# A change to a kernel

A Trainium2 kernel in raw Bass for eight cores. Each change is traced through the code before it is run; then its result is given, and at the end why.

## The inputs

From the reference program:

~~~python
kernel_name = 'mk_adj_resnorm_d1_adj_r2_9a4e15'
_drawn_inputs = setup_inputs
def setup_inputs(seed: int=0):
    np.random.seed(seed)
    _w = jnp.asarray
    def _rec_inputs():
        import jax
        import jax.numpy as jnp
        _gk = jax.random.key(seed)
        x = 7.22e-05 + 1 * jax.random.normal(jax.random.fold_in(_gk, 1), (128, 128, 512), jnp.float32)
        _a = jax.random.bernoulli(jax.random.fold_in(_gk, 2), 0.03125, (128, 128, 128))
        _a = jnp.logical_or(_a, jnp.eye(128, dtype=bool))
        adj = _a.astype(jnp.int32)
        return (x, adj)
    x, adj = _rec_inputs()
    def _L0_gnn_setup():
        import jax, jax.numpy as jnp
        import numpy as np
        import math
        D_MODEL = 512
        N_HEADS = 16
        D_HEAD = D_MODEL // N_HEADS
        B, S = (4, 1024)
        key = jax.random.key(seed)
        ks = jax.random.split(key, 10)
        x = jax.random.normal(ks[0], (B, S, D_MODEL), dtype=jnp.float32)
        mask = jax.random.randint(ks[1], (B, S, S), 0, 2, dtype=jnp.int32)
        eye = jnp.eye(S, dtype=jnp.int32)[None]
        mask = jnp.maximum(mask, eye)
        std = 1.0 / math.sqrt(D_MODEL)
        Wq = jax.random.normal(ks[2], (D_MODEL, D_MODEL), dtype=jnp.float32) * std
        Wk = jax.random.normal(ks[3], (D_MODEL, D_MODEL), dtype=jnp.float32) * std
        Wv = jax.random.normal(ks[4], (D_MODEL, D_MODEL), dtype=jnp.float32) * std
        Wo = jax.random.normal(ks[5], (D_MODEL, D_MODEL), dtype=jnp.float32) * std
        bq = jnp.zeros((D_MODEL,), dtype=jnp.float32)
        bk = jnp.zeros((D_MODEL,), dtype=jnp.float32)
        bv = jnp.zeros((D_MODEL,), dtype=jnp.float32)
        bo = jnp.zeros((D_MODEL,), dtype=jnp.float32)
        return {'x': x, 'mask': mask, 'Wq': Wq, 'bq': bq, 'Wk': Wk, 'bk': bk, 'Wv': Wv, 'bv': bv, 'Wo': Wo, 'bo': bo}
    _L0_gnn_all = _L0_gnn_setup()
    _L0_gnn_in = {k: v for k, v in _L0_gnn_all.items() if k in ('Wq', 'bq', 'Wk', 'bk', 'Wv', 'bv', 'Wo', 'bo')}
    del _L0_gnn_all
    return {'x': x, 'adj': adj, 'L0_gnn_Wq': _L0_gnn_in['Wq'], 'L0_gnn_bq': _L0_gnn_in['bq'], 'L0_gnn_Wk': _L0_gnn_in['Wk'], 'L0_gnn_bk': _L0_gnn_in['bk'], 'L0_gnn_Wv': _L0_gnn_in['Wv'], 'L0_gnn_bv': _L0_gnn_in['bv'], 'L0_gnn_Wo': _L0_gnn_in['Wo'], 'L0_gnn_bo': _L0_gnn_in['bo']}
def setup_inputs(seed=0):
    import zlib
    import numpy as np
    out = dict(_drawn_inputs(seed))
    spreads = {'L0_gnn_bq': (0.0, 0.1),
     'L0_gnn_bk': (0.0, 0.1),
     'L0_gnn_bv': (0.0, 0.1),
     'L0_gnn_bo': (0.0, 0.1)}
    factors = {}
    for name, (base, spread) in spreads.items():
        noise = np.random.default_rng([zlib.crc32(name.encode()), seed]).standard_normal(out[name].shape)
        drawn = base * np.exp(spread * noise) if base else spread * noise
        out[name] = jnp.asarray(drawn.astype(out[name].dtype))
    for name, factor in factors.items():
        out[name] = (out[name] * factor).astype(out[name].dtype)
    return out
~~~

## The kernel

This version passes the check below.

~~~python
from contextlib import ExitStack
import concourse.bass as bass
import numpy as np
from concourse import mybir
ALU = mybir.AluOpType
ACT = mybir.ActivationFunctionType
F32 = mybir.dt.float32
F32R = mybir.dt.float32r
I32 = mybir.dt.int32
AX_X = mybir.AxisListType.X
NCORES = 8
P = 128
GB = 4
DH = 32
MASKED = -3.0e38
EPS = 1e-5
def gnn_attention(nc, xT, x, adj, Wk, Wq, Wv, Wo, bkqv, bo, out):
    NB, S, D = x.shape
    KC = D // P
    H = D // DH
    HC = H // KC
    TOK = GB * S
    NG = NB // GB
    SCALE = float(DH) ** -0.5
    assert S == P and KC == GB == HC == 4 and NB % GB == 0 and NG >= 2 and NG % 2 == 0
    NU = NG * KC
    K, Q, V, O = range(4)
    A, B = range(2)
    ROW_SLOTS = 8
    V_SLOTS = 7
    OT_SLOTS = 6
    LAST = NU - 1
    FINAL = NB - GB
    WARM_UP = 10
    with ExitStack() as ctx:
        def sb(name, shape, dt=F32):
            return ctx.enter_context(nc.sbuf_tensor(name, shape, dt))
        def bank(name, shape):
            return ctx.enter_context(nc.psum_tensor(name, shape, F32))
        def sem(name):
            return ctx.enter_context(nc.semaphore(name))
        w_hi = [sb(f"w{w}_hi", [P, KC, D], F32R) for w in "kqvo"]
        w_lo = [sb(f"w{w}_lo", [P, KC, D], F32R) for w in "kqvo"]
        x_raw = sb("x_raw", [P, 2, TOK])
        w_raw = sb("w_raw", [P, D])
        xT_hi = [sb(f"xT_hi{i}", [P, KC, TOK], F32R) for i in range(2)]
        xT_lo = [sb(f"xT_lo{i}", [P, KC, TOK], F32R) for i in range(2)]
        k_all = sb("k_all", [P, 2, TOK])
        q_all = sb("q_all", [P, 2, TOK])
        v = sb("v", [P, V_SLOTS, D])
        probs = [sb(f"probs{i}", [P, H, S]) for i in range(2)]
        probsT = sb("probsT", [P, H, S])
        oT_hi = sb("oT_hi", [P, OT_SLOTS, TOK], F32R)
        oT_lo = sb("oT_lo", [P, OT_SLOTS, TOK], F32R)
        rows = sb("rows", [P, ROW_SLOTS, D])
        adj_in = sb("adj_in", [P, GB, S], I32)
        mask_add = sb("mask_add", [P, 2, GB, S])
        ident = sb("ident", [P, P])
        ident_r = sb("ident_r", [P, P], F32R)
        bias_cols = sb("bias_cols", [P, 3 * KC])
        bo_all = sb("bo_all", [P, D])
        neg_max = sb("neg_max", [P, 2, H])
        exp_sum = sb("exp_sum", [P, 2, H])
        inv_sum = sb("inv_sum", [P, 2, H])
        moments = sb("moments", [P, GB, 6])
        mean_var = sb("mean_var", [P, GB, 2])
        var_eps = sb("var_eps", [P, GB])
        rstd = sb("rstd", [P, GB])
        shift = sb("shift", [P, GB])
        minus_mean = sb("minus_mean", [P, GB])
        minus_half = sb("minus_half", [P, 2])
        eps = sb("eps", [P, 2])
        scores = bank("scores", [P, HC, GB * S])
        pT_bank = [bank(f"pT_bank{i}", [P, HC * S]) for i in range(2)]
        kq_bank = bank("kq_bank", [P, TOK])
        oy_bank = bank("oy_bank", [P, TOK])
        x_loaded = [[sem(f"x{i}_loaded{c}") for c in range(KC)] for i in range(2)]
        w_loaded = [[sem(f"w{w}_loaded{i}") for i in range(KC)] for w in "kqvo"]
        biases_loaded, bo_loaded = sem("biases_loaded"), sem("bo_loaded")
        adj_loaded = [sem(f"adj_loaded{i}") for i in range(GB)]
        rows_loaded = [sem(f"rows_loaded{i}") for i in range(ROW_SLOTS)]
        rows_stored = [sem(f"rows_stored{i}") for i in range(ROW_SLOTS)]
        cleared, ident_ready = sem("cleared"), sem("ident_ready")
        w_hi_ready = [sem(f"w{w}_hi_ready") for w in "kqvo"]
        w_lo_ready = [sem(f"w{w}_lo_ready") for w in "kqvo"]
        xT_hi_ready = sem("xT_hi_ready")
        xT_lo_first, xT_lo_ready = sem("xT_lo_first"), sem("xT_lo_ready")
        k_done, k_ready = sem("k_done"), sem("k_ready")
        q_done, q_ready = sem("q_done"), sem("q_ready")
        scores_done, masked, max_ready = sem("scores_done"), sem("masked"), sem("max_ready")
        exp_ready, inv_ready, probs_ready = sem("exp_ready"), sem("inv_ready"), sem("probs_ready")
        pT_done, pT_ready = sem("pT_done"), sem("pT_ready")
        mask_ready, v_done, v_ready = sem("mask_ready"), sem("v_done"), sem("v_ready")
        o_done, o_hi_ready, o_lo_ready = sem("o_done"), sem("o_hi_ready"), sem("o_lo_ready")
        y_done, bo_added, y_added = sem("y_done"), sem("bo_added"), sem("y_added")
        moments_ready, mean_ready = sem("moments_ready"), sem("mean_ready")
        var_ready, rstd_ready, normed = sem("var_ready"), sem("rstd_ready"), sem("normed")
        rows_hi_ready, rows_lo_ready = sem("rows_hi_ready"), sem("rows_lo_ready")
        minus_ready, shift_ready, final_normed = sem("minus_ready"), sem("shift_ready"), sem("final_normed")
        def w_staged(w, i):
            if w == V:
                return probs[1][:, HC * i:HC * (i + 1), :].rearrange("p h k -> p (h k)")
            if w < V and i < 2:
                return probs[0][:, HC * (2 * i + w):HC * (2 * i + w + 1), :].rearrange("p h k -> p (h k)")
            if w < V:
                return rows[:, GB, :] if (w, i) == (Q, 3) else v[:, GB + 2 * (i - 2) + w, :]
            return (rows[:, GB + 1, :], x_raw[:, 0, :], x_raw[:, 1, :], w_raw[:])[i]
        def bias(w, c):
            return bias_cols[:, KC * w + c:KC * w + c + 1]
        def x_staged(g, c):
            if g == 0:
                return probsT[:, HC * c:HC * (c + 1), :].rearrange("p h q -> p (h q)")
            return rows[:, c, :] if g == 1 else x_raw[:, c % 2, :]
        def v_batch(u, slot):
            r = u % KC
            if u < 2:
                b = 2 * u + slot
            elif r == 3:
                b = u + 2 + slot
            elif (r, slot) in ((0, A), (2, B)):
                b = u + 3 - r // 2
            else:
                return None
            return b if b < NB else None
        def o_batch(u, slot):
            r = u % KC
            if u >= KC and (r == 1 or (r, slot) in ((0, B), (2, A))):
                return u - 4 + (r == 2 or (r, slot) == (1, B))
            return None
        def o_batches(u):
            return [o_batch(u, slot) for slot in (A, B) if o_batch(u, slot) is not None]
        def o_bank(b, slot=None):
            if b < FINAL - 1:
                return pT_bank[slot][:]
            return (oy_bank[:], kq_bank[:])[b - FINAL + 1] if b <= FINAL else scores[:, b - FINAL - 1, :]
        def oT_cells(u):
            return oT_hi[:, u % OT_SLOTS, :], oT_lo[:, u % OT_SLOTS, :]
        def row_parts(b):
            return xT_hi[NG % 2][:, b - FINAL, :], xT_lo[NG % 2][:, b - FINAL, :]
        def ot_bank(u, half=None):
            if half == 1:
                return scores[:, HC - 1, :]
            return kq_bank[:] if 0 < u < LAST - 1 else oy_bank[:]
        def ot_cols(half):
            return slice(0, TOK) if half is None else slice(half * TOK // 2, (half + 1) * TOK // 2)
        def qk_bank(u, which):
            return oy_bank if which == Q else kq_bank
        def row_slot(b):
            return b % ROW_SLOTS
        def row_uses(b):
            return b // ROW_SLOTS + 1
        def row_cells(b):
            return rows[:, row_slot(b), :]
        def heads(i):
            return slice(HC * i, HC * (i + 1))
        def upto(eng, semaphore, count):
            if count > 0:
                eng.wait_ge(semaphore, count)
        def splits_x(u):
            g, r = u // KC + 1, u % KC
            if not 2 <= g < NG or r > 1:
                return []
            return [(g, 2 * r), (g, 2 * r + 1)]
        block = ctx.enter_context(nc.Block())
        @block.sync
        def _(sp):
            def load_x(g, c):
                if g == 2 and c < 2:
                    sp.wait_ge(w_lo_ready[O], c + 2)
                elif g >= 2:
                    sp.wait_ge(xT_lo_ready, KC * (g - 2) + c - 1)
                sp.dma_start(x_staged(g, c), xT[g, c]).then_inc(x_loaded[g % 2][c], 16)
            def load_weight(w, dram, i):
                sp.dma_start(w_staged(w, i), dram[i]).then_inc(w_loaded[w][i], 16)
            def load_adj(b):
                upto(sp, mask_ready, b - GB + 1)
                sp.dma_start(adj_in[:, b % GB, :], adj[b]).then_inc(adj_loaded[b % GB], 16)
            def load_rows(b):
                if b < GB:
                    sp.wait_ge(xT_lo_first, KC + b + 1)
                elif b < GB + 2:
                    sp.wait_ge(*((w_lo_ready[Q], KC) if b == GB else (w_lo_ready[O], 1)))
                upto(sp, rows_stored[row_slot(b)], 16 * (row_uses(b) - 1))
                sp.dma_start(row_cells(b), x[b]).then_inc(rows_loaded[row_slot(b)], 16)
            def store(b):
                if FINAL <= b < NB - 1:
                    sp.wait_ge(final_normed, b - FINAL + 1)
                else:
                    sp.wait_ge(normed, min(b, FINAL) + 1)
                sp.dma_start(out[b], row_cells(b)).then_inc(rows_stored[row_slot(b)], 16)
            load_weight(K, Wk, 0)
            for c in range(KC):
                load_x(0, c)
            load_weight(Q, Wq, 0)
            load_weight(K, Wk, 1)
            load_weight(Q, Wq, 1)
            sp.dma_start(bias_cols[:], bkqv).then_inc(biases_loaded, 16)
            for b in range(GB):
                load_adj(b)
            for i in range(KC):
                load_weight(V, Wv, i)
            load_weight(K, Wk, 2)
            load_weight(Q, Wq, 2)
            load_weight(K, Wk, 3)
            load_weight(Q, Wq, 3)
            for c in range(KC):
                load_x(1, c)
            for i in range(KC):
                load_weight(O, Wo, i)
            for b in range(GB, 2 * GB):
                load_adj(b)
            sp.dma_start(bo_all[:], bo.partition_broadcast(P)).then_inc(bo_loaded, 16)
            for b in range(GB):
                load_rows(b)
            load_x(2, 0)
            load_x(2, 1)
            for u in range(3, NU):
                if u >= KC and u + 4 < NB:
                    load_adj(u + 4)
                for b in o_batches(u - 1):
                    store(b)
                for g, c in splits_x(u):
                    if c < 2:
                        load_x(g, c + 2)
                    elif g + 1 < NG:
                        load_x(g + 1, c - 2)
                if u + 1 < FINAL:
                    load_rows(u + 1)
                elif u + 1 == FINAL:
                    for b in range(FINAL, NB):
                        load_rows(b)
            for b in range(FINAL, NB):
                store(b)
            for slot in range(ROW_SLOTS):
                sp.wait_ge(rows_stored[slot], 16 * len(range(slot, NB, ROW_SLOTS)))
        @block.gpsimd
        def _(pool):
            def w_low(w, i):
                pool.wait_ge(w_hi_ready[w], i + 1)
                nc.gpsimd.tensor_tensor(w_lo[w][:, i, :], w_staged(w, i), w_hi[w][:, i, :].bitcast(F32),
                                        ALU.subtract).then_inc(w_lo_ready[w], 1)
            def xT_low(g, c):
                pool.wait_ge(xT_hi_ready, KC * g + c + 1)
                nc.gpsimd.tensor_tensor(xT_lo[g % 2][:, c, :], x_staged(g, c),
                                        xT_hi[g % 2][:, c, :].bitcast(F32),
                                        ALU.subtract).then_inc(xT_lo_ready, 1)
            def mask(b):
                g, i = divmod(b, GB)
                pool.wait_ge(adj_loaded[i], 16 * (g + 1))
                upto(pool, masked, KC * KC * (g - 1))
                nc.gpsimd.tensor_scalar(mask_add[:, g % 2, i, :], adj_in[:, i, :], 0.0, MASKED,
                                        ALU.is_equal, ALU.mult).then_inc(mask_ready, 1)
            def add_bo(b):
                if b == 0:
                    pool.wait_ge(bo_loaded, 16)
                pool.wait_ge(rows_loaded[row_slot(b)], 16 * row_uses(b))
                nc.gpsimd.tensor_tensor(row_cells(b), row_cells(b), bo_all[:],
                                        ALU.add).then_inc(bo_added, 1)
            def inverse_deviation(b):
                cell = slice(b % GB, b % GB + 1)
                pool.wait_ge(mean_ready, b + 1)
                nc.gpsimd.tensor_tensor(var_eps[:, cell], mean_var[:, b % GB, 1:2], eps[:, :1],
                                        ALU.add).then_inc(var_ready, 1)
                pool.wait_ge(var_ready, b + 1)
                nc.gpsimd.tensor_tensor(rstd[:, cell], var_eps[:, cell], minus_half[:, :1],
                                        ALU.pow).then_inc(rstd_ready, 1)
            def final_scales(b):
                two = slice(b % GB, b % GB + 2)
                pool.wait_ge(mean_ready, b + 2)
                nc.gpsimd.tensor_tensor(var_eps[:, two], mean_var[:, two, 1], eps[:],
                                        ALU.add).then_inc(var_ready, 2)
                nc.gpsimd.tensor_scalar(minus_mean[:, two], mean_var[:, two, 0], -1.0, None,
                                        ALU.mult).then_inc(minus_ready, 1)
                pool.wait_ge(var_ready, b + 2)
                nc.gpsimd.tensor_tensor(rstd[:, two], var_eps[:, two], minus_half[:],
                                        ALU.pow).then_inc(rstd_ready, 2)
                pool.wait_ge(minus_ready, (b - FINAL) // 2 + 1)
                pool.wait_ge(rstd_ready, b + 2)
                nc.gpsimd.tensor_tensor(shift[:, two], minus_mean[:, two], rstd[:, two],
                                        ALU.mult).then_inc(shift_ready, 2)
            nc.gpsimd.memset(ident[:], 0.0).then_inc(cleared, 1)
            pool.wait_ge(cleared, 1)
            nc.gpsimd.affine_select(out=ident[:], in_=ident[:], compare_op=ALU.not_equal, fill=1.0, base=0,
                                    pattern=[[-1, P]], channel_multiplier=1).then_inc(ident_ready, 1)
            pool.wait_ge(ident_ready, 1)
            nc.gpsimd.tensor_copy(ident_r[:], ident[:]).then_inc(ident_ready, 1)
            nc.gpsimd.memset(minus_half[:], -0.5).then_inc(cleared, 1)
            nc.gpsimd.memset(eps[:], EPS).then_inc(cleared, 1)
            for b in range(GB):
                mask(b)
            pool.wait_ge(cleared, 3)
            for u in range(1, NU):
                for b in o_batches(u - 1):
                    inverse_deviation(b)
                if u == 2:
                    for i in range(KC):
                        w_low(O, i)
                if u < KC:
                    mask(u + GB - 1)
                if u == KC - 1:
                    mask(u + GB)
                if u >= KC and u + 4 < NB:
                    mask(u + 4)
                for g, c in splits_x(u):
                    xT_low(g, c)
                for b in o_batches(u + 1) if u < FINAL else ():
                    add_bo(b)
                if u == FINAL:
                    for b in range(FINAL - 3, NB):
                        add_bo(b)
            final_scales(FINAL)
            final_scales(FINAL + 2)
        @block.scalar
        def _(act):
            def w_high(w, i):
                act.wait_ge(w_loaded[w][i], 16)
                nc.scalar.activation(w_hi[w][:, i, :], w_staged(w, i), ACT.Copy).then_inc(w_hi_ready[w], 1)
            def xT_high(g, c):
                act.wait_ge(x_loaded[g % 2][c], 16 * (g // 2 + 1))
                upto(act, q_done, KC * (g - 1))
                nc.scalar.activation(xT_hi[g % 2][:, c, :], x_staged(g, c), ACT.Copy).then_inc(xT_hi_ready, 1)
            def k_out(u):
                c = u % KC
                act.wait_ge(k_done, u + 1)
                upto(act, scores_done, u - 1)
                nc.scalar.activation(k_all[:, u % 2, :], kq_bank[:],
                                     ACT.Identity, bias=bias(K, c)).then_inc(k_ready, 1)
            def exps(u, i):
                two = u % 2
                act.wait_ge(max_ready, GB * u + i + 1)
                for h in range(HC * i, HC * (i + 1)):
                    last = nc.scalar.activation(probs[two][:, h, :], probs[two][:, h, :], ACT.Exp,
                                                bias=neg_max[:, two, h:h + 1],
                                                accum_out=exp_sum[:, two, h:h + 1])
                last.then_inc(exp_ready, 1)
            def probsT_out(u, i):
                act.wait_ge(pT_done, GB * u + i + 1)
                if u == 0:
                    act.wait_ge(xT_lo_first, KC)
                upto(act, o_done, u)
                nc.scalar.activation(probsT[:, heads(i), :].rearrange("p h q -> p (h q)"), pT_bank[i % 2][:],
                                     ACT.Copy).then_inc(pT_ready, 1)
            def oT_high(u, half=None):
                cols = ot_cols(half)
                act.wait_ge(o_done, u + 1 + (half or 0))
                upto(act, y_done, GB * ((u - OT_SLOTS) // KC + 1))
                nc.scalar.activation(oT_cells(u)[0][:, cols], ot_bank(u, half)[:, cols], ACT.Identity,
                                     bias=bias(V, u % KC)).then_inc(o_hi_ready, 1)
            def rows_high(b):
                act.wait_ge(bo_added, b + 1)
                act.wait_ge(q_done, FINAL)
                nc.scalar.activation(row_parts(b)[0], row_cells(b), ACT.Copy).then_inc(rows_hi_ready, 1)
            def final_result(b):
                cell = slice(b % GB, b % GB + 1)
                act.wait_ge(rows_lo_ready, b - FINAL + 1)
                act.wait_ge(shift_ready, b - FINAL + 1)
                nc.scalar.activation(row_cells(b), o_bank(b), ACT.Identity, bias=shift[:, cell],
                                     scale=rstd[:, cell]).then_inc(final_normed, 1)
            w_high(K, 0)
            for c in range(KC):
                xT_high(0, c)
            w_high(Q, 0)
            w_high(K, 1)
            w_high(Q, 1)
            act.wait_ge(biases_loaded, 16)
            k_out(0)
            w_high(V, 0)
            w_high(V, 1)
            w_high(V, 2)
            k_out(1)
            w_high(V, 3)
            w_high(K, 2)
            w_high(Q, 2)
            w_high(K, 3)
            for i in range(GB):
                exps(0, i)
            w_high(Q, 3)
            k_out(2)
            for i in range(GB):
                probsT_out(0, i)
            for i in range(GB):
                exps(1, i)
                xT_high(1, i)
            k_out(3)
            oT_high(0)
            for u in range(2, LAST):
                for g, c in splits_x(u):
                    xT_high(g, c)
                if u == FINAL + 1:
                    for b in range(FINAL, NB):
                        rows_high(b)
                if u > 2:
                    k_out(u + 1)
                for i in range(GB):
                    probsT_out(u - 1, i)
                if u < LAST - 1:
                    oT_high(u - 1)
                exps(u, 0)
                exps(u, 1)
                if u == LAST - 1:
                    oT_high(u - 1)
                exps(u, 2)
                exps(u, 3)
                if u == 2:
                    for i in range(KC):
                        w_high(O, i)
            probsT_out(LAST - 1, 0)
            probsT_out(LAST - 1, 1)
            exps(LAST, 0)
            probsT_out(LAST - 1, 2)
            probsT_out(LAST - 1, 3)
            exps(LAST, 1)
            oT_high(LAST - 1)
            exps(LAST, 2)
            exps(LAST, 3)
            for i in range(GB):
                probsT_out(LAST, i)
            oT_high(LAST, 0)
            oT_high(LAST, 1)
            for b in range(FINAL, NB - 1):
                final_result(b)
        @block.vector
        def _(dve):
            def w_low(w, i):
                dve.wait_ge(w_hi_ready[w], i + 1)
                nc.vector.tensor_tensor(w_lo[w][:, i, :], w_staged(w, i), w_hi[w][:, i, :].bitcast(F32),
                                        ALU.subtract).then_inc(w_lo_ready[w], 1)
            def xT_low(g, c):
                dve.wait_ge(xT_hi_ready, KC * g + c + 1)
                nc.vector.tensor_tensor(xT_lo[g % 2][:, c, :], x_staged(g, c),
                                        xT_hi[g % 2][:, c, :].bitcast(F32),
                                        ALU.subtract).then_inc(xT_lo_first, 1)
            def q_out(u):
                c = u % KC
                dve.wait_ge(q_done, u + 1)
                upto(dve, scores_done, u - 1)
                nc.vector.tensor_scalar(q_all[:, u % 2, :], qk_bank(u, Q)[:], bias(Q, c), SCALE,
                                        ALU.add, ALU.mult).then_inc(q_ready, 1)
            def masked_scores(u, i):
                g = u // KC
                if u % KC == 0:
                    dve.wait_ge(mask_ready, GB * g + i + 1)
                dve.wait_ge(scores_done, u + 1)
                if (u, i) == (0, 0):
                    dve.wait_ge(w_lo_ready[K], 2)
                    dve.wait_ge(w_lo_ready[Q], 2)
                if (u, i) == (1, 0):
                    dve.wait_ge(w_lo_ready[V], KC)
                upto(dve, pT_done, GB * (u - 2) + i + 1)
                nc.vector.tensor_tensor(probs[u % 2][:, heads(i), :],
                                        scores[:, :, i * S:(i + 1) * S],
                                        mask_add[:, g % 2, i, :].unsqueeze(1).broadcast_to([P, HC, S]),
                                        ALU.add).then_inc(masked, 1)
            def maxima(u, i):
                two = u % 2
                dve.wait_ge(masked, GB * u + i + 1)
                nc.vector.tensor_reduce(neg_max[:, two, heads(i)], probs[two][:, heads(i), :], axis=AX_X,
                                        op=ALU.max, negate=True).then_inc(max_ready, 1)
            def masked_maxima(u, i):
                masked_scores(u, i)
                masked_scores(u, i + 1)
                maxima(u, i)
                maxima(u, i + 1)
            def normalise(u, i):
                two = u % 2
                dve.wait_ge(exp_ready, GB * u + i + 1)
                nc.vector.reciprocal(inv_sum[:, two, heads(i)], exp_sum[:, two, heads(i)]).then_inc(inv_ready, 1)
                dve.wait_ge(inv_ready, GB * u + i + 1)
                nc.vector.tensor_tensor(probs[two][:, heads(i), :], probs[two][:, heads(i), :],
                                        inv_sum[:, two, heads(i)].unsqueeze(2).broadcast_to([P, HC, S]),
                                        ALU.mult).then_inc(probs_ready, 1)
            def oT_low(u, half=None):
                cols = ot_cols(half)
                dve.wait_ge(o_hi_ready, u + 1 + (half or 0))
                hi, lo = oT_cells(u)
                nc.vector.scalar_tensor_tensor(lo[:, cols], ot_bank(u, half)[:, cols], bias(V, u % KC),
                                               hi[:, cols].bitcast(F32), ALU.add,
                                               ALU.subtract).then_inc(o_lo_ready, 1)
            def v_out(b, slot):
                dve.wait_ge(v_done, b + 1)
                upto(dve, o_done, KC * ((b - V_SLOTS) // GB + 1))
                if b in (GB, GB + 2):
                    dve.wait_ge(w_lo_ready[K], 3 + (b - GB) // 2)
                if b == GB + 1:
                    dve.wait_ge(w_lo_ready[Q], 3)
                nc.vector.tensor_copy(v[:, b % V_SLOTS, :], pT_bank[slot][:]).then_inc(v_ready, 1)
            def residual(b, slot=None):
                dve.wait_ge(y_done, b + 1)
                dve.wait_ge(bo_added, b + 1)
                nc.vector.tensor_tensor(row_cells(b), o_bank(b, slot), row_cells(b),
                                        ALU.add).then_inc(y_added, 1)
            def rows_low(b):
                dve.wait_ge(rows_hi_ready, b - FINAL + 1)
                hi, lo = row_parts(b)
                nc.vector.tensor_tensor(lo, row_cells(b), hi.bitcast(F32),
                                        ALU.subtract).then_inc(rows_lo_ready, 1)
            def moments_of(b):
                if b < FINAL:
                    dve.wait_ge(y_added, b + 1)
                    nc.vector.bn_stats(moments[:, b % GB, :], row_cells(b)).then_inc(moments_ready, 1)
                else:
                    dve.wait_ge(y_done, b + 1)
                    nc.vector.bn_stats(moments[:, b % GB, :], o_bank(b)).then_inc(moments_ready, 1)
            def mean_and_variance(b):
                dve.wait_ge(moments_ready, b + 1)
                nc.vector.bn_aggr(mean_var[:, b % GB, :], moments[:, b % GB, :]).then_inc(mean_ready, 1)
            def result(b):
                cell = b % GB
                dve.wait_ge(rstd_ready, b + 1)
                nc.vector.tensor_scalar(row_cells(b), row_cells(b) if b < FINAL else o_bank(b), mean_var[:, cell, 0:1],
                                        rstd[:, cell:cell + 1], ALU.subtract, ALU.mult).then_inc(normed, 1)
            def evict(u, slot):
                if v_batch(u, slot) is not None:
                    v_out(v_batch(u, slot), slot)
                if o_batch(u, slot) is not None:
                    residual(o_batch(u, slot), slot)
            w_low(K, 0)
            for c in range(KC):
                xT_low(0, c)
            w_low(Q, 0)
            w_low(K, 1)
            w_low(Q, 1)
            dve.wait_ge(biases_loaded, 16)
            q_out(0)
            for i in range(KC):
                w_low(V, i)
            masked_maxima(0, 0)
            masked_maxima(0, 2)
            w_low(K, 2)
            q_out(1)
            normalise(0, 0)
            evict(0, A)
            normalise(0, 1)
            w_low(Q, 2)
            normalise(0, 2)
            evict(0, B)
            normalise(0, 3)
            w_low(K, 3)
            masked_maxima(1, 0)
            masked_maxima(1, 2)
            q_out(2)
            normalise(1, 0)
            evict(1, A)
            normalise(1, 1)
            w_low(Q, 3)
            normalise(1, 2)
            evict(1, B)
            normalise(1, 3)
            for c in range(KC):
                xT_low(1, c)
            oT_low(0)
            for u in range(2, LAST):
                for b in o_batches(u - 1):
                    moments_of(b)
                    mean_and_variance(b)
                for b in o_batches(u - 1):
                    result(b)
                if u == FINAL + 1:
                    for b in range(FINAL, NB):
                        rows_low(b)
                if u < LAST - 1:
                    q_out(u + 1)
                    masked_maxima(u, 0)
                    oT_low(u - 1)
                    masked_maxima(u, 2)
                    normalise(u, 0)
                    evict(u, A)
                    normalise(u, 1)
                    evict(u, B)
                    normalise(u, 2)
                    normalise(u, 3)
            masked_maxima(LAST - 1, 0)
            masked_maxima(LAST - 1, 2)
            q_out(LAST)
            oT_low(LAST - 2)
            normalise(LAST - 1, 0)
            normalise(LAST - 1, 1)
            masked_scores(LAST, 0)
            masked_scores(LAST, 1)
            maxima(LAST, 0)
            residual(FINAL - 1)
            maxima(LAST, 1)
            normalise(LAST - 1, 2)
            normalise(LAST - 1, 3)
            masked_maxima(LAST, 2)
            moments_of(FINAL - 1)
            mean_and_variance(FINAL - 1)
            oT_low(LAST - 1)
            normalise(LAST, 0)
            result(FINAL - 1)
            normalise(LAST, 1)
            normalise(LAST, 2)
            normalise(LAST, 3)
            oT_low(LAST, 0)
            oT_low(LAST, 1)
            for b in range(FINAL, NB):
                moments_of(b)
                mean_and_variance(b)
            result(NB - 1)
        @block.tensor
        def _(pe):
            def three_passes(dst, left, right, ready=None, chunks=range(KC)):
                for c in chunks:
                    if ready is not None:
                        ready(c)
                    for a, b in ((0, 0), (0, 1), (1, 0)):
                        last = nc.tensor.matmul(dst, left[a](c), right[b](c), start=(c == 0 and a == b),
                                                stop=(c == KC - 1 and a == 1))
                return last
            def x_ready(g, c):
                if g < 2:
                    pe.wait_ge(xT_lo_first, KC * g + c + 1)
                else:
                    pe.wait_ge(xT_lo_ready, KC * (g - 2) + c + 1)
            def project(u, which, done, chunks=range(KC)):
                g, m = divmod(u, KC)
                def ready(c):
                    if u < KC:
                        pe.wait_ge(w_lo_ready[which], m + 1)
                    x_ready(g, c)
                last = three_passes(qk_bank(u, which)[:],
                                    [lambda c: w_hi[which][:, m, P * c:P * (c + 1)],
                                     lambda c: w_lo[which][:, m, P * c:P * (c + 1)]],
                                    [lambda c: xT_hi[g % 2][:, c, :], lambda c: xT_lo[g % 2][:, c, :]],
                                    ready if m == 0 or g == 0 else None, chunks)
                if KC - 1 in chunks:
                    last.then_inc(done, 1)
            def k_of(u):
                upto(pe, k_ready, u)
                if u >= 4:
                    pe.wait_ge(o_lo_ready, u - 2)
                project(u, K, k_done)
            def q_of(u):
                upto(pe, q_ready, u)
                if u == 3:
                    pe.wait_ge(o_lo_ready, 1)
                project(u, Q, q_done)
            def v_of(b, u, slot):
                g, cols = b // GB, slice(b % GB * S, (b % GB + 1) * S)
                upto(pe, pT_ready, GB * (u - 1) + 3 + slot)
                def ready(c):
                    if b == 0:
                        pe.wait_ge(w_lo_ready[V], c + 1)
                    x_ready(g, c)
                three_passes(pT_bank[slot][:],
                             [lambda c: xT_hi[g % 2][:, c, cols], lambda c: xT_lo[g % 2][:, c, cols]],
                             [lambda c: w_hi[V][:, c, :], lambda c: w_lo[V][:, c, :]],
                             ready if b % GB == 0 else None).then_inc(v_done, 1)
            def scores_of(u):
                pe.wait_ge(k_ready, u + 1)
                pe.wait_ge(q_ready, u + 1)
                upto(pe, masked, GB * u)
                for i in range(GB):
                    cols = slice(i * S, (i + 1) * S)
                    for j in range(HC):
                        head = slice(DH * j, DH * (j + 1))
                        last = nc.tensor.matmul(scores[:, j, cols], q_all[head, u % 2, cols], k_all[head, u % 2, cols],
                                                start=True, stop=True, tile_position=(DH * j, 0))
                last.then_inc(scores_done, 1)
            def probs_transposed(u, i):
                pe.wait_ge(probs_ready, GB * u + i + 1)
                if i >= 2:
                    pe.wait_ge(pT_ready, GB * u + i - 1)
                elif v_batch(u, i) is not None:
                    pe.wait_ge(v_ready, v_batch(u, i) + 1)
                elif u < LAST - 1 and o_batch(u, i) is not None:
                    pe.wait_ge(y_added, o_batch(u, i) + 1)
                else:
                    upto(pe, pT_ready, GB * (u - 1) + 3 + i)
                for j in range(HC):
                    last = nc.tensor.transpose(pT_bank[i % 2][:, j * S:(j + 1) * S],
                                               probs[u % 2][:, HC * i + j, :], ident[:])
                last.then_inc(pT_done, 1)
            def attention_out(u, half=None):
                g, c = divmod(u, KC)
                pe.wait_ge(v_ready, GB * (g + 1))
                if u == 0:
                    pe.wait_ge(q_ready, 3)
                else:
                    pe.wait_ge(o_lo_ready, u)
                    pe.wait_ge(k_ready, min(u + 3, NU))
                if u == LAST - 1:
                    pe.wait_ge(y_added, FINAL)
                for i in range(GB) if half is None else (2 * half, 2 * half + 1):
                    pe.wait_ge(pT_ready, GB * u + i + 1)
                    for j in range(HC):
                        h = HC * c + j
                        last = nc.tensor.matmul(ot_bank(u, half)[DH * j:DH * (j + 1), i * S:(i + 1) * S],
                                                v[:, (GB * g + i) % V_SLOTS, DH * h:DH * (h + 1)],
                                                probsT[:, HC * i + j, :],
                                                start=True, stop=True, tile_position=(0, DH * j))
                last.then_inc(o_done, 1)
            def output_projection(b, slot=None, chunks=range(KC)):
                g, cols = b // GB, slice(b % GB * S, (b % GB + 1) * S)
                def ready(c):
                    if b == 0:
                        pe.wait_ge(w_lo_ready[O], c + 1)
                    pe.wait_ge(o_lo_ready, KC * g + c + 1 + (b >= NB - GB // 2 and c == KC - 1))
                last = three_passes(o_bank(b, slot),
                                    [lambda c: oT_cells(KC * g + c)[0][:, cols],
                                     lambda c: oT_cells(KC * g + c)[1][:, cols]],
                                    [lambda c: w_hi[O][:, c, :], lambda c: w_lo[O][:, c, :]],
                                    ready if b % GB == 0 or b >= FINAL else None, chunks)
                if KC - 1 in chunks:
                    last.then_inc(y_done, 1)
            def fill(u, slot):
                if v_batch(u, slot) is not None:
                    v_of(v_batch(u, slot), u, slot)
                if o_batch(u, slot) is not None:
                    upto(pe, pT_ready, GB * (u - 1) + 3 + slot)
                    output_projection(o_batch(u, slot), slot)
            def keep_clock(count):
                for _ in range(count):
                    nc.tensor.matmul(scores[:, 0, :P], ident[:], ident[:], start=True, stop=True)
            def add_rows(b):
                pe.wait_ge(ident_ready, 2)
                pe.wait_ge(rows_lo_ready, b - FINAL + 1)
                for part in row_parts(b):
                    nc.tensor.matmul(o_bank(b), ident_r[:], part, start=False, stop=False)
            pe.wait_ge(ident_ready, 1)
            keep_clock(WARM_UP)
            for c in range(KC):
                project(0, K, k_done, (c,))
                keep_clock((2, 1, 1, 0)[c])
            q_of(0)
            k_of(1)
            scores_of(0)
            q_of(1)
            fill(0, A)
            fill(0, B)
            for u in range(1, LAST):
                k_of(u + 1)
                if u == 2:
                    attention_out(0)
                probs_transposed(u - 1, 0)
                probs_transposed(u - 1, 1)
                if u in (1, LAST - 1):
                    scores_of(u)
                    probs_transposed(u - 1, 2)
                    probs_transposed(u - 1, 3)
                    q_of(u + 1)
                else:
                    q_of(u + 1)
                    probs_transposed(u - 1, 2)
                    probs_transposed(u - 1, 3)
                    scores_of(u)
                if u > 1:
                    attention_out(u - 1)
                if u == LAST - 1:
                    scores_of(LAST)
                fill(u, A)
                fill(u, B)
            probs_transposed(LAST - 1, 0)
            probs_transposed(LAST - 1, 1)
            pe.wait_ge(o_lo_ready, LAST - 1)
            output_projection(FINAL, None, (0, 1))
            probs_transposed(LAST - 1, 2)
            probs_transposed(LAST - 1, 3)
            attention_out(LAST - 1)
            pe.wait_ge(masked, GB * NU)
            for b in range(FINAL + 1, NB):
                output_projection(b, None, (0, 1))
            for b in range(FINAL, NB):
                output_projection(b, None, (2,))
            for i in range(GB):
                probs_transposed(LAST, i)
            attention_out(LAST, 0)
            attention_out(LAST, 1)
            for b in range(FINAL, NB):
                add_rows(b)
            for b in range(FINAL, NB):
                output_projection(b, None, (3,))
def kernel(x, adj, L0_gnn_Wq, L0_gnn_bq, L0_gnn_Wk, L0_gnn_bk, L0_gnn_Wv, L0_gnn_bv, L0_gnn_Wo, L0_gnn_bo):
    import concourse.bacc as bacc
    from concourse.bass_utils import run_bass_kernel_spmd
    x, adj = np.asarray(x), np.asarray(adj)
    NB, S, D = x.shape
    per_core, KC = NB // NCORES, D // P
    def column_blocks(w):
        return np.asarray(w).reshape(KC, P, KC, P).transpose(2, 1, 0, 3).reshape(KC, P, D)
    def row_chunks(w):
        return np.asarray(w).reshape(KC, P, D)
    def columns(b):
        return np.asarray(b).reshape(KC, P).T
    shared = {
        "Wk": column_blocks(L0_gnn_Wk), "Wq": column_blocks(L0_gnn_Wq),
        "Wv": row_chunks(L0_gnn_Wv), "Wo": row_chunks(L0_gnn_Wo),
        "bkqv": np.concatenate([columns(b) for b in (L0_gnn_bk, L0_gnn_bq, L0_gnn_bv)], axis=1),
        "bo": np.asarray(L0_gnn_bo),
    }
    maps = []
    for core in range(NCORES):
        own = slice(core * per_core, (core + 1) * per_core)
        xT = x[own].reshape(per_core // GB, GB * S, KC, P).transpose(0, 2, 3, 1)
        arrays = {"xT": xT, "x": x[own], "adj": adj[own], **shared}
        maps.append({name: np.ascontiguousarray(a) for name, a in arrays.items()})
    nc = bacc.Bacc("TRN2", target_bir_lowering=False, num_devices=1)
    args = [nc.dram_tensor(name, a.shape, mybir.dt.from_np(a.dtype), kind="ExternalInput").ap()
            for name, a in maps[0].items()]
    args.append(nc.dram_tensor("result", (per_core, S, D), F32, kind="ExternalOutput").ap())
    gnn_attention(nc, *args)
    r = run_bass_kernel_spmd(nc, maps, core_ids=list(range(NCORES)))
    return np.concatenate([r.results[c]["result"] for c in range(NCORES)], axis=0)
~~~

## The check

Each version is built for the chip and then run in the instruction-level simulator with its race detector on. The run must end, and the outputs must be finite and agree with the reference within bounds. A version can fail by a data race, a semaphore race, a deadlock, NaN or inf, wrong values, a read of memory that it has not written, or a refusal by the build. The simulator fills memory that was never written with NaN and refuses most reads of bytes that still belong to an earlier tile. The race detector takes semaphore waits and drains, with what follows from them, as order. Queue order serves between TensorE's matmuls and transposes, except in the row-tile case below; on another engine it does not order a compute instruction's write after an earlier compute instruction's read, whatever the distance. It also counts as data races, when nothing orders them, two engines on one PSUM bank and 32-partition quadrant, reads included; two matmuls from different row tiles of one tiling mode into one bank and quadrant; and two Pool instructions in which different Q7 cores both read or both write the same 16 partitions, the cores being counted from each operand's start partition. A wait on an engine's compute instruction covers its earlier compute instructions. Most reads of SBUF or PSUM bytes last written under another tensor's name are refused, padding included.

## Change 1, to the kernel above

~~~diff
--- before.py
+++ after.py
@@ -393,11 +393,11 @@
                     k_out(u + 1)
                 for i in range(GB):
                     probsT_out(u - 1, i)
-                if u < LAST - 1:
+                if 2 < u < LAST - 1:
                     oT_high(u - 1)
                 exps(u, 0)
                 exps(u, 1)
-                if u == LAST - 1:
+                if u in (2, LAST - 1):
                     oT_high(u - 1)
                 exps(u, 2)
                 exps(u, 3)
@@ -558,11 +558,17 @@
                 if u == FINAL + 1:
                     for b in range(FINAL, NB):
                         rows_low(b)
-                if u < LAST - 1:
+                if u == 2:
+                    masked_maxima(u, 0)
+                    masked_maxima(u, 2)
+                    q_out(u + 1)
+                    oT_low(u - 1)
+                elif u < LAST - 1:
                     q_out(u + 1)
                     masked_maxima(u, 0)
                     oT_low(u - 1)
                     masked_maxima(u, 2)
+                if u < LAST - 1:
                     normalise(u, 0)
                     evict(u, A)
                     normalise(u, 1)
@@ -734,7 +740,7 @@
                     attention_out(0)
                 probs_transposed(u - 1, 0)
                 probs_transposed(u - 1, 1)
-                if u in (1, LAST - 1):
+                if u in (1, 2, LAST - 1):
                     scores_of(u)
                     probs_transposed(u - 1, 2)
                     probs_transposed(u - 1, 3)
~~~

### Trace

1. Diff, in order.
 - ACT, u=2: `oT_high(1)` moves from before `exps(2,0)` to after `exps(2,1)` (kq_bank, oT_hi slot 1, o_hi_ready).
 - DVE, u=2: new order is all four masked scores and maxima, then `q_out(3)`, then `oT_low(1)` (scores, probs[0], neg_max, oy_bank, kq_bank).
 - DVE: `normalise` and `evict` sit under a second `if u < LAST - 1`.
 - PE, u=2: `scores_of(2)` comes before `probs_transposed(1,2)`, `probs_transposed(1,3)` and `q_of(3)`.

2. Constants: 128 batches over 8 cores give NB=16, NG=4, NU=16, LAST=15, FINAL=12. On DVE, u=2 takes the new arm, u=3..13 the old order, and u=14 neither arm. Normalise and evict run once each for u=2..13. On ACT, u=2 and u=14 call oT_high late and u=3..13 early, so each u has exactly one call. Total increments are unchanged.

3. PE at u=2 in the new order:
 - `k_of(3)`: k_ready>=3.
 - `attention_out(0)`: v_ready>=4, q_ready>=3, k_ready>=3, pT_ready 1..4.
 - pT(1,0): probs_ready>=5, v_ready>=3.
 - pT(1,1): probs_ready>=6, v_ready>=4.
 - `scores_of(2)`: k_ready>=3, q_ready>=3, masked>=8.
 - pT(1,2): probs_ready>=7, pT_ready>=5. pT(1,3): probs_ready>=8, pT_ready>=6.
 - `q_of(3)`: q_ready>=3, o_lo_ready>=1.
 - `attention_out(1)`: o_lo_ready>=1, k_ready>=4, pT_ready 5..8.

4. Can DVE block PE? DVE issues normalise(1,*), xT_low(1,*) and oT_low(0), then waits for scores_done>=3. PE reaches scores_of(2) needing only q_out(2), masked(1,*) and normalise(1,0..1), all earlier on DVE. The later probs_ready 7 and 8 are also earlier, as is o_lo_ready=1. `oT_low(0)` needs `oT_high(0)`, which follows `k_out(3)`; that needs k_done=4 and scores_done=2, and o_done=1 comes from attention_out(0), before the moved scores. No cycle there.

5. Can ACT block? ACT runs probsT_out(1,0..3) before exps(2,0), so pT_ready reaches 8 without any maximum of u=2. exps(2,0) and exps(2,1) need max_ready 9 and 10, which depend on scores_of(2) and on earlier work. oT_high(1) then needs o_done=2, whose PE predecessors need pT_ready 8, k_ready 4 and o_lo_ready 1. DVE q_out(3) needs q_done=4, free of exps. oT_low(1) needs o_hi_ready=2, and ACT gets there with max 9 and 10 already issued. exp_ready 9 precedes normalise(2,0). The chain ends.

6. Is kq_bank safe? k_out(3) reads it; attention_out(1) waits k_ready>=4 before writing. oT_high(1) waits o_done>=2, and oT_low(1) waits o_hi_ready>=2, so the two readers never overlap. k_of(4) needs `o_lo_ready, u - 2`, that is 2, after both reads. Delaying both readers only delays that writer.

7. Is oy_bank safe? attention_out(0) writes it, oT_high(0) and oT_low(0) read it, q_of(3) waits o_lo_ready>=1, q_out(3) waits q_done>=4, and q_of(4) waits q_ready>=4. The Trainium skill's PSUM page counts even two readers in one bank and quadrant as a collision; this chain separates them.

8. Are the moved scores safe? The old contents are consumed at masked>=8. Each j writes its own bank, so row tiles do not share a bank. Operand slot 0 holds k_out(2) and q_out(2), both awaited; q_out(3) and k_out(3) write slot 1 after scores_done>=2. k_out(4) and q_out(4) wait for 3.

9. probs[0]: masked_scores(2,i) waits `pT_done, GB * (u - 2) + i + 1`, i+1, covering the PE read of that head group and the normalise(0,i) behind it. maxima(2,i) overwrite neg_max slot 0 after exps(0,i), whose exp_ready DVE awaited. exps(2,i) overwrite exp_sum after reciprocal(0,i), reached through inv_ready and then max_ready.

10. pT banks: pT(1,2) waits the copy-out of pT(1,0), pT(1,3) that of pT(1,1). v_of(4) in slot B waits pT_ready>=8, and v_out(4) waits v_done>=5 plus w_lo_ready[K]>=3. probsT_out(1,*) waits o_done>=1; probsT_out(2,*) waits o_done>=2.

11. Counted waits: masked, max_ready, q_ready, o_hi_ready and o_lo_ready each keep one incrementing engine and their u order. At u=3, k_of(4), q_of(4), scores_of(3) and attention_out(2) find the same totals. Pool's earliest masked wait is 16, at u=4, still reached at u=3.

12. Values are unaffected, since no operand changed. The riskiest access is the delayed pair of kq_bank reads, closed by `pe.wait_ge(o_lo_ready, u - 2)` before k_of(4). The forecast is a pass.

Verdict before the run: it passes the check (chance of passing: 95 in 100).

### Result

The version passed the check. It also gave the right result on a Trainium2 chip.

## Why change 1 passed

A near version deadlocked:

~~~text
DeadlockException: Deadlock detected!
simulate(): machine quiescent with 17 timeline(s) still parked — deadlock:
  core 0 I-107: parked on SemWait { wait: SyncWait { sync_type: semaphore, id: 158, ant_name: Some("xT_lo_ready"), wait_mode: sem_ge_imm, wait_value: Some(1), wait_reg: None }, receive_overhead_ns: 0 }
  core 0 I-1217: parked on SemWait { wait: SyncWait { sync_type: semaphore, id: 175, ant_name: Some("o_hi_ready"), wait_mode: sem_ge_imm, wait_value: Some(2), wait_reg: None }, receive_overhead_ns: 7 }
[cut]
~~~

From that version to this one:

~~~diff
--- before.py
+++ after.py
@@ -398,5 +398,5 @@
                 exps(u, 0)
                 exps(u, 1)
-                if u == LAST - 1:
+                if u in (2, LAST - 1):
                     oT_high(u - 1)
                 exps(u, 2)
~~~

At u=2 the easiest break is the handoff of oT(1). The first ACT condition becomes `2 < u < LAST - 1`, so only `if u in (2, LAST - 1):` still issues `oT_high(1)`. On DVE, `oT_low(1)` waits for `o_hi_ready` at 2. PE's `k_of(4)` waits for `o_lo_ready` at 2 before it rewrites `kq_bank`.

The near version kept `if u == LAST - 1:`. At u=2 neither ACT branch fires, `o_hi_ready` stays at 1, and the message shows I-1217 parked on `o_hi_ready` for value 2. I-107, parked on `xT_lo_ready` for 1, is likely SP's `load_x(2, 2)`. Its count comes from Pool's `xT_low(2, 0)`, which needs ACT's `xT_high(2, 0)` at u=4. ACT likely stops before that in `k_out(4)`, because `k_of(4)` is never released.

The passing order has no cycle. PE reaches `scores_of(2)` through work that does not need the maxima of u=2. ACT issues all of `probsT_out(1, i)` before `exps(2, 0)`, so `attention_out(1)` can finish and release `oT_high(1)`. The wait of `oT_low(1)` on `o_hi_ready` also keeps the two readers of `kq_bank` apart. The deciding rule comes from the code, and the message confirms it: each counted wait needs its increment to be issued.

The trace in hindsight. The forecast was right. Step 2 decided it with "each u has exactly one call", which the near version violates at u=2; step 5 showed that the late call can be reached.

Step 3 is false in giving `attention_out(0)` the wait "k_ready>=3": its u == 0 branch waits only `q_ready` at 3 besides `v_ready` and `pT_ready`. The `k_ready` wait for 3 stands in `k_of(3)`.

Step 4 is false in "needing only q_out(2), masked(1,*) and normalise(1,0..1)": PE also needs `v_ready` at 4, from DVE's `evict(1, B)`, which follows `normalise(1, 2)`. That is still ahead of `masked_maxima(2, 0)`, so no cycle follows. The pass settles the deadlock and race doubts of steps 4 to 10 for the simulator.

To carry over. When a call is moved between two conditional places in an unrolled loop, count for every index that exactly one place issues it. Then check that each counted wait on its semaphore can be reached before anything it feeds.
